# A change to a kernel

A Trainium2 kernel in raw Bass for eight cores. Each change is traced through the code before it is run; then its result is given, and at the end why.

## The inputs

From the reference program:

~~~python
kernel_name = 'mk_prb_d1_jaxref_2048_850e49'
def setup_inputs(seed: int = 0):
    np.random.seed(seed)
    _w = jnp.asarray
    def _L0_attn_setup():
        import jax, jax.numpy as jnp
        import numpy as np
        EMBED_DIM = 2048
        NUM_HEADS = 16
        HEAD_DIM = EMBED_DIM // NUM_HEADS
        KV_C = 512
        Q_C = 1536
        B, S = (2, 2048)
        SCALE = 1.0 / np.sqrt(HEAD_DIM)
        key = jax.random.key(seed)
        ks = jax.random.split(key, 6)
        init = lambda k, shape: jax.random.normal(k, shape, dtype=jnp.float32) / np.sqrt(shape[1])
        return {'x': jax.random.normal(ks[0], (B, S, EMBED_DIM), dtype=jnp.float32), 'w_dq': init(ks[1], (Q_C, EMBED_DIM)), 'w_uq': init(ks[2], (NUM_HEADS * HEAD_DIM, Q_C)), 'w_dkv': init(ks[3], (KV_C, EMBED_DIM)), 'w_ukv': init(ks[4], (2 * NUM_HEADS * HEAD_DIM, KV_C)), 'w_out': init(ks[5], (EMBED_DIM, EMBED_DIM))}
    _L0_attn_in = _L0_attn_setup()
    def _L0_ffn_setup():
        import jax, jax.numpy as jnp
        import numpy as np
        EPS = 1e-05
        def _weight_quant(w):
            scale = jnp.clip(jnp.mean(jnp.abs(w)), EPS, None)
            wq = jnp.clip(jnp.round(w / scale), -1.0, 1.0) * scale
            return w + jax.lax.stop_gradient(wq - w)
        def _act_quant(x):
            scale = 127.0 / jnp.clip(jnp.max(jnp.abs(x), axis=-1, keepdims=True), EPS, None)
            xq = jnp.clip(jnp.round(x * scale), -128.0, 127.0) / scale
            return x + jax.lax.stop_gradient(xq - x)
        def _bitlinear(x, w):
            return jnp.einsum('...i,oi->...o', _act_quant(x), _weight_quant(w))
        key = jax.random.key(seed)
        k1, k2, k3, k4 = jax.random.split(key, 4)
        d_model, d_ffn = (2048, 8192)
        B, S = (4, 2048)
        x = jax.random.normal(k1, (B, S, d_model), dtype=jnp.float32)
        w_gate = jax.random.normal(k2, (d_ffn, d_model), dtype=jnp.float32) * d_model ** (-0.5)
        w_up = jax.random.normal(k3, (d_ffn, d_model), dtype=jnp.float32) * d_model ** (-0.5)
        w_down = jax.random.normal(k4, (d_model, d_ffn), dtype=jnp.float32) * d_ffn ** (-0.5)
        return {'x': x, 'w_gate': w_gate, 'w_up': w_up, 'w_down': w_down}
    _L0_ffn_in = _L0_ffn_setup()
    _d = {
        "L0_attn_x": _L0_attn_in["x"],
        "L0_attn_w_dq": _L0_attn_in["w_dq"],
        "L0_attn_w_uq": _L0_attn_in["w_uq"],
        "L0_attn_w_dkv": _L0_attn_in["w_dkv"],
        "L0_attn_w_ukv": _L0_attn_in["w_ukv"],
        "L0_attn_w_out": _L0_attn_in["w_out"],
        "L0_ffn_w_gate": _L0_ffn_in["w_gate"],
        "L0_ffn_w_up": _L0_ffn_in["w_up"],
        "L0_ffn_w_down": _L0_ffn_in["w_down"],
    }
    _x0 = _d["L0_attn_x"]
    _d["L0_attn_x"] = jax.random.normal(jax.random.fold_in(jax.random.key(seed), 1), (2, 4096, 2048), dtype=_x0.dtype)
    del _x0
    return _d
~~~

## The kernel

This version passes the check below. Parts that the changes do not touch are left out, as marked.

~~~python
import math
import contextlib
import numpy as np
import ml_dtypes
import concourse.bass as bass
import concourse.mybir as mybir
from concourse.bass_utils import run_bass_kernel_spmd
F32 = mybir.dt.float32
BF16 = mybir.dt.bfloat16
F16 = mybir.dt.float16
I32 = mybir.dt.int32
I16 = mybir.dt.int16
AF = mybir.ActivationFunctionType
ALU = mybir.AluOpType
AX = mybir.AxisListType.X
NCORES = 8
D = 2048
FD = 16
QCD = 12
KVCD = 4
HN = 16
FF = 8192
FH = FF // 128
NK = 4096
NKC = 32
NT = 36
NQ = 1024
NQT = 8
SCALE = 1.0 / math.sqrt(128.0)
F16B = 1536.0
EPS = 1e-5
EXPB = -5.0
MASKED = -30000.0
KB = 1024
SB0 = 16512
NW = float(D) * FF
SWEEP = [(k // 4, k, k % 4, None) for k in (0, 4, 1, 5, 2, 6, 3, 7)]
SWEEP += [(1, k, 0, None) for k in (0, 1, 2, 3) + tuple(range(8, 20))]
SWEEP += [(None, k, 0, (k - 20) // 4) for k in range(20, NKC)]
assert len(SWEEP) == NT
def items_of(h):
    fl = [f for j in range(8) for f in (("k", h + 1, j), ("v", h + 1, j))] if h + 1 < HN else []
    return fl[:3] + [("o", h - 1, 0)] + fl[3:] if h >= 1 else fl
FIRST_ITEMS = [f for j in range(8) for f in (("k", 0, j), ("v", 0, j))]
ALL_ITEMS = FIRST_ITEMS + [f for h in range(HN) for f in items_of(h)] + [("o", HN - 1, 0)]
ITEM_NO = {f: i + 1 for i, f in enumerate(ALL_ITEMS)}
NITEM = len(ALL_ITEMS)
LAST_FILL = ITEM_NO["v", HN - 1, 7]
NU, NV, NS = 12, 80, 42
NG = 3 * FH - NU - NV - NS
V_FIRST, S_FIRST, G_FIRST = NU, NU + NV, NU + NV + NS
V_RING, S_RING = 4, 2
V_AFTER = (1, 2, 4, 5, 7, 8, 10, 11, 13, 14, 15)
S_AFTER = (3, 8, 14, 19, 25, 31)
XR = 6
FILL_AT = {1 + k * 35 // 30: (2 + k // 2, 2 * (k % 2)) for k in range(30)}
H_SLOT = [(p + 2) % 4 if p < 22 else p % 2 for p in range(FH // 2 - 2)]
H_USE = [1 + H_SLOT[:p].count(s) for p, s in enumerate(H_SLOT)]
H_PREV = [max([q for q in range(p) if H_SLOT[q] == s], default=None) for p, s in enumerate(H_SLOT)]
def h_place(n):
    return (n + 4) % FH
def build_nc():
    nc = bass.Bass("TRN2", target_bir_lowering=False)
    xk_d = nc.dram_tensor("xk", [NK, D], F32, kind="ExternalInput").ap()
    wdq_d = nc.dram_tensor("wdqt", [QCD, 128, D], F32, kind="ExternalInput").ap()
    wuq_d = nc.dram_tensor("wuqt", [FD, 128, 1536], F32, kind="ExternalInput").ap()
    wdkv_d = nc.dram_tensor("wdkvt", [KVCD, 128, D], F32, kind="ExternalInput").ap()
    wukv_d = nc.dram_tensor("wukvp", [4, 128, 2 * D], F32, kind="ExternalInput").ap()
    wo_d = nc.dram_tensor("wot", [FD, 128, D], F32, kind="ExternalInput").ap()
    wg_d = nc.dram_tensor("wgt", [FH, 128, D], F32, kind="ExternalInput").ap()
    wu_d = nc.dram_tensor("wut", [FH, 128, D], F32, kind="ExternalInput").ap()
    wd_d = nc.dram_tensor("wdt", [FH, 128, D], F32, kind="ExternalInput").ap()
    xot_d = nc.dram_tensor("xot", [FD, 128, NQ], F32, kind="ExternalInput").ap()
    masks_d = nc.dram_tensor("masks", [128, 128], BF16, kind="ExternalInput").ap()
    ident_d = nc.dram_tensor("identc", [128, 128], BF16, kind="ExternalInput").ap()
    cid_d = nc.dram_tensor("cidc", [1, 8], I32, kind="ExternalInput").ap()
    y_d = nc.dram_tensor("y", [D, NQ], F32, kind="ExternalOutput").ap()
    hs_d = nc.dram_tensor("hs", [FH // 2, 128, 2 * NQ], F32).ap()
    aos_d = nc.dram_tensor("aos", [FD, 128, NQ], BF16).ap()
    xqs_d = nc.dram_tensor("xqs", [NQT, 128, D], F16).ap()
    def at(name, shape, dt, kb):
        return nc.alloc_sbuf_tensor_at(name, shape, dt, offset=SB0 + int(kb * KB))
    identb = at("identb", [128, 128], BF16, 0)
    masksb = at("masksb", [128, 128], BF16, 206)
    qcur = tuple(at("qcur%d" % i, [128, NQ], BF16, 0.5 + 2 * i) for i in range(2))
    small = {}
    off = 4.5 * KB
    for name, shape, dt in (
            ("mv", [128, NKC, 2], F32), ("lnv", [128, NKC], F32), ("rstd", [128, NKC], F32),
            ("nbias", [128, NKC], F32), ("bst", [128, 2, 4, 6], F32), ("scq", [128, 8], F32),
            ("xnmax", [128, 8], F32), ("acc3", [128, 4], F32), ("thr", [128, 16], F32),
            ("sgs", [128, 8], F32),
            ("hlow", [128, 8], F32), ("vec", [128, 4, 8], F32), ("identf", [128, 128], F32), ("auxs", [128, 16], F32),
            ("cpool", [128, 4], F32), ("rcp", [128, 8], F32), ("onesf", [128, 128], F32), ("cids", [1, 16], I32)):
        small[name] = nc.alloc_sbuf_tensor_at(name, shape, dt, offset=SB0 + int(off))
        off += 4 * math.prod(shape[1:])
        off = (off + 31) // 32 * 32
    assert off <= 8 * KB, off
    mv, lnv, rstd, nbias, bst = (small["mv"], small["lnv"], small["rstd"], small["nbias"], small["bst"])
    scq, xnmax, acc3, thr = small["scq"], small["xnmax"], small["acc3"], small["thr"]
    sgs, hlow = small["sgs"], small["hlow"]
    vec, identf, auxs, cpool = small["vec"], small["identf"], small["auxs"], small["cpool"]
# ... lines 103 to 125 left out
    kg = at("kg", [128, 2, NK], BF16, 140)
    vg = at("vg", [128, 2, NKC, 130], BF16, 175.5)
    ptile = at("ptile", [128, 4, 512], BF16, 194)
    onrm = at("onrm", [128, 8, 128], BF16, 198)
    xqfm = at("xqfm", [128, NQT, FD, 128], F16, 108)
    tsum = at("tsum", [128, 3, 4, 8, 128], F16, 8)
    gst = at("gst", [128, 2, D], F32, 40)
# ... lines 133 to 161 left out
    pp = tuple(nc.alloc_psum_tensor("pp%d" % i, [128, 1024], F32) for i in range(4))
# ... lines 163 to 166 left out
    def sem(name):
        return stack.enter_context(nc.semaphore(name))
    c_id, c_in, c_set = sem("c_id"), sem("c_in"), sem("c_set")
    x_in = tuple(sem("x_in%d" % i) for i in range(XR))
    wk_in, wr_in = tuple(sem("wk_in%d" % i) for i in range(4)), tuple(sem("wr_in%d" % i) for i in range(5))
    wu_c = tuple(sem("wu_c%d" % i) for i in range(4))
# ... lines 173 to 206 left out
    def acc_col(k, half=0):
        return accTw[:, k // 64, 2 * (k % 64) + half:2 * (k % 64) + half + 1]
    def heads_out(bank_no):
        return pp[bank_no // 2].ap()[:, 512 * (bank_no % 2):512 * (bank_no % 2) + 387].rearrange(
            "p (b c) -> p b c", c=129)
    sums_out = (heads_out(0), heads_out(2)[:, 0:2, :], heads_out(1))
    onrm_out = (onrm[:, 0:3, :], onrm.ap().rearrange("p (a b) c -> p a b c", b=4)[:, :, 3, :], onrm[:, 4:7, :])
    def hq(n):
        n = h_place(n)
        part, first = (0, 0) if n < 34 else (1, 34) if n < 50 else (2, 50)
        return hqs[part][:, n - first, :]
    def gate_w(n, k):
        return tw[:, n % 2, 0, 8 * k:8 * k + 8, :]
    def up_w(n, k):
        return tw[:, n % 2, 1, 8 * k:8 * k + 8, :]
    def own(half, k):
        return xqfm[:, 4 * half:4 * half + 4, 8 * k:8 * k + 8, :]
    def hqint(n):
        n = h_place(n)
        part, first = (0, 0) if n < 34 else (1, 34) if n < 50 else (2, 50)
        return hqi[part][:, n - first, :]
    def sync_prog(e):
        e.dma_start(out=identb[:], in_=ident_d).then_inc(c_id, 16)
        for it in range(XR):
            e.dma_start(out=xrs[it][:], in_=xk_d[it * 128:(it + 1) * 128, :]).then_inc(x_in[it], 16)
        e.dma_start(out=masksb[:], in_=masks_d).then_inc(c_in, 16)
        e.dma_start(out=cids[0:1, 0:8], in_=cid_d).then_inc(c_in, 16)
        for it in range(XR, NKC):
            e.wait_ge(xn_s, it - XR + 1)
            e.dma_start(out=xrs[it % XR][:], in_=xk_d[it * 128:(it + 1) * 128, :]).then_inc(x_in[it % XR], 16)
        def load_own(it):
            if it < 2:
                e.wait_ge(xn_s, NKC - 5 + it)
            else:
                e.wait_ge(xqn_s, it - 1)
            e.dma_start(out=xo[:, it % 2, :], in_=xk_d[it * 128:(it + 1) * 128, :]).then_inc(xo_ld[it % 2], 16)
        def store_own(it):
            e.wait_ge(xt_v, 2 * (it + 1))
            e.dma_start(out=xqs_d[it], in_=xqf[:, it % 2, :, :].rearrange("p f c -> p (f c)")
                        ).then_inc(xqs_o[it % 2], 16)
        def load_sum(u):
            if u == 0:
                e.wait_ge(xn_s, NKC)
            elif u == 1:
                e.wait_ge(dkv_mm, NKC)
            elif u >= 3:
                e.wait_ge(p_u, u - 2)
            e.dma_start(out=usum[u % 3][:], in_=scale_blocks[u]).then_inc(p_in[u % 3], 16)
        load_own(0)
        load_own(1)
        for u in range(3):
            load_sum(u)
        load_own(2)
        load_own(3)
        load_sum(3)
        for it in range(4, NQT):
            load_own(it)
            store_own(it - 4)
            load_sum(it)
        for it in range(4, NQT):
            store_own(it)
            load_sum(it + 4)
        e.wait_ge(qp_mm, 2 * QCD)
        for b in range(NV):
            if b >= V_RING:
                e.wait_ge(p_v, 2 * (b - V_RING + 1))
            e.dma_start(out=svr[:, b % V_RING, :], in_=scale_blocks[V_FIRST + b]).then_inc(v_in[b % V_RING], 16)
        e.wait_ge(p_v, 2 * NV)
        e.wait_ge(xqs_o[0], 64)
        e.wait_ge(xqs_o[1], 64)
        e.dma_start(out=xqfm.ap().rearrange("p t f c -> p t (f c)"), in_=xqs_d.rearrange("t p c -> p t c")
                    ).then_inc(xqf_in, 16)
        e.wait_ge(kv_ev, LAST_FILL)
        for n in range(FH):
            if n in (2, 3):
                e.wait_ge(t0_v, 2 * n - 3)
            elif n >= 4:
                e.wait_ge(gt_s, n - 3)
            e.dma_start(out=gst[:, n % 2, :], in_=wg_d[n]).then_inc(gw_in[n % 2], 16)
            if n in (2, 3):
                e.wait_ge(t0_v, 2 * n - 2)
            elif n >= 4:
                e.wait_ge(ut_s, n - 3)
            e.dma_start(out=ust[:, n % 2, :], in_=wu_d[n]).then_inc(uw_in[n % 2], 16)
        def load_h(p):
            if p == 0:
                e.wait_ge(hs_o[0], 16 * 15)
                e.wait_ge(hs_o[1], 16 * 15)
                e.wait_ge(h_v, FH)
            elif p == 1:
                e.wait_ge(hx_t, 1)
                e.wait_ge(hm_v, FH)
            elif p in (2, 3):
                e.wait_ge(hq_v, 2 * (p - 1))
            else:
                e.wait_ge(hq_v, 2 * H_PREV[p] + 6)
            e.dma_start(out=hpair[H_SLOT[p]].ap().rearrange("p a c -> p (a c)"), in_=hs_d[p]
                        ).then_inc(hb_in[H_SLOT[p]], 16)
        def load_wd(m):
            if m == 0:
                e.wait_ge(m3, FH)
            if m >= 2:
                e.wait_ge(dt_s, m - 1)
            e.dma_start(out=dst[:, m % 2, :], in_=wd_d[m]).then_inc(d_in[m % 2], 16)
        for p in range(9):
            load_h(p)
        load_wd(0)
        load_wd(1)
        for p in range(9, 16):
            load_h(p)
        for b in range(16):
            if b < 14:
                load_h(16 + b)
            load_wd(b + 2)
        def load_y(oc):
            if oc == 0:
                e.wait_ge(d1_mm, 16)
                e.wait_ge(hq_v, FH)
                e.wait_ge(ao_o[0], 128)
                e.wait_ge(ao_o[1], 128)
            if oc >= 2:
                e.wait_ge(y_v, oc - 1)
            e.dma_start(out=xos[:, oc % 2, :], in_=xot_d[oc]).then_inc(xo_in[oc % 2], 16)
            e.dma_start(out=aoi[:, oc % 2, :], in_=aos_d[oc]).then_inc(ao_in[oc % 2], 16)
        load_wd(18)
        load_wd(19)
        load_y(0)
        load_y(1)
        load_wd(20)
        load_wd(21)
        load_y(2)
        load_y(3)
        for oc in range(4, FD):
            for m in range(22 + 4 * (oc - 4), min(26 + 4 * (oc - 4), FH)):
                load_wd(m)
            load_y(oc)
        e.wait_ge(y_v, FD + 1)
        e.dma_start(out=y_d[128 * (FD - 1):128 * FD, 512:1024], in_=hst[:, 3, 512:1024]).then_inc(y_l, 16)
        for s in range(4):
            e.wait_ge(y_o[s], 64)
        e.wait_ge(y_l, 16)
    def pool_prog(e):
        for cc in range(KVCD):
            e.wait_ge(x_in[cc], 16)
            e.dma_start(out=wdkv[:, cc, :, :].rearrange("p f c -> p (f c)"), in_=wdkv_d[cc]).then_inc(wk_in[cc], 16)
        def load_query_weight(n):
            if n < 5:
                e.wait_ge(xn_s, 20 + 2 * n)
            else:
                e.wait_ge(qp_mm, 2 * (n - 4))
            if n < QCD:
                e.dma_start(out=wring[n % 5][:], in_=wdq_d[n]).then_inc(wr_in[n % 5], 16)
            else:
                e.dma_start(out=wring[n % 5][:, 0:1536], in_=wuq_d[n - QCD]).then_inc(wr_in[n % 5], 16)
        def load_kv_weight(p):
            e.dma_start(out=wukv[:, p, :, :, :].rearrange("p u g c -> p (u g c)"), in_=wukv_d[p]).then_inc(wu_c[p], 16)
        for n in range(QCD + FD):
            load_query_weight(n)
            if n == 10:
                e.wait_ge(xn_s, NKC)
                load_kv_weight(0)
        e.wait_ge(qp_mm, 2 * (QCD + FD))
        e.wait_ge(p_u, NU)
        e.wait_ge(xqn_s, NQT)
        for b in range(NS):
            if b >= S_RING:
                e.wait_ge(p_s, 2 * (b - S_RING + 1))
            e.dma_start(out=ssr[:, b % S_RING, :], in_=scale_blocks[S_FIRST + b]).then_inc(s_in[b % S_RING], 16)
            if b in (2, 4, 6):
                load_kv_weight(b // 2)
        e.wait_ge(pv_mm, NT * HN)
        for j in range(2):
            e.dma_start(out=sgb[:, j, :], in_=scale_blocks[G_FIRST + j]).then_inc(pg_in[j], 16)
        for n in range(1, FH + 1):
            if n + 1 < NG:
                e.wait_ge(p_g, n)
                e.dma_start(out=sgb[:, (n + 1) % 2, :], in_=scale_blocks[G_FIRST + n + 1]).then_inc(pg_in[(n + 1) % 2], 16)
            if n == NG + 2:
                e.wait_ge(p_g, NG)
                for oc in range(4):
                    e.dma_start(out=wob[:, oc, :, :].rearrange("p f c -> p (f c)"), in_=wo_d[oc]).then_inc(wo_in[oc], 16)
            e.wait_ge(h_v, n)
            if n % 2 == 0 and n <= FH - 4:
                s = (n // 2 - 1) % 2
                e.dma_start(out=hs_d[n // 2 - 1], in_=hst[:, 2 * s:2 * s + 2, :].rearrange("p a c -> p (a c)")
                            ).then_inc(hs_o[s], 16)
        e.wait_ge(hm_v, FH)
        for oc in range(4, 6):
            e.dma_start(out=wob[:, oc, :, :].rearrange("p f c -> p (f c)"), in_=wo_d[oc]).then_inc(wo_in[oc], 16)
        for oc in range(FD):
            e.wait_ge(ao_v, oc + 1)
            e.dma_start(out=aos_d[oc], in_=aob[:, oc % 2, :]).then_inc(ao_o[oc % 2], 16)
            if oc + 6 < FD:
                e.dma_start(out=wob[:, oc % 6, :, :].rearrange("p f c -> p (f c)"), in_=wo_d[oc + 6]
                            ).then_inc(wo_in[oc % 6], 16)
        for oc in range(FD - 1):
            e.wait_ge(y_v, oc + 1)
            e.dma_start(out=y_d[oc * 128:(oc + 1) * 128, :], in_=hst[:, oc % 4, :]).then_inc(y_o[oc % 4], 16)
        e.wait_ge(y_v, FD)
        e.dma_start(out=y_d[128 * (FD - 1):128 * FD, 0:512], in_=hst[:, 3, 0:512]).then_inc(y_o[3], 16)
        for s in range(4):
            e.wait_ge(y_o[s], 64)
        e.wait_ge(y_l, 16)
    def act_prog(e):
        def dkv_evac(d):
            gi, cc = divmod(d, KVCD)
            e.wait_ge(dkv_mm, d + 1)
            e.activation(out=ckv[:, cc, gi * 512:(gi + 1) * 512], in_=banks[cc], func=AF.Identity).then_inc(dkv_s, 1)
        def abs_full(k, buf, ready, n, done):
            e.wait_ge(ready, n)
            e.activation(out=buf, in_=buf, func=AF.Abs, accum_out=acc_col(k)).then_inc(done, 1)
        e.wait_ge(c_set, 5)
        e.activation(out=auxs[:, 15:16], in_=cpool[:, 0:1], func=AF.Exp)
        for i in range(NKC + 1):
            if i < NKC:
                e.wait_ge(bn_v, i + 1)
                e.activation(out=lnv[:, i:i + 1], in_=mv[:, i, 1:2], func=AF.Ln, bias=EPS).then_inc(ll_s, 1)
                e.wait_ge(ll_s, i + 1)
                e.activation(out=rstd[:, i:i + 1], in_=lnv[:, i:i + 1], func=AF.Exp, scale=-0.5).then_inc(ls_s, 1)
            if i < 3 or i >= 4:
                j = i if i < 3 else i - 1
                e.wait_ge(nb_v, j + 1)
                if j >= 3:
                    e.wait_ge(tp_mm, 2 * (j - 2))
                e.activation(out=xntb[:, j % 3, :], in_=xrs[j % XR][:], func=AF.Identity, scale=rstd[:, j:j + 1],
                             bias=nbias[:, j:j + 1]).then_inc(xn_s, 1)
                if j >= 5:
                    dkv_evac(j - 5)
        for d in range(NKC - 5, NKC):
            dkv_evac(d)
        for it in range(NQT):
            c = slice(it, it + 1)
            e.wait_ge(xo_ld[it % 2], 16 * (it // 2 + 1))
            if it >= 1:
                e.wait_ge(xqr_s, it)
            e.activation(out=xnq[:], in_=xo[:, it % 2, :], func=AF.Identity, scale=rstd[:, c], bias=nbias[:, c]
                         ).then_inc(xqn_s, 1)
            e.wait_ge(xq_sc, it + 1)
            if it >= 1:
                e.wait_ge(xq_v, it)
            e.activation(out=xqi[:], in_=xnq[:], func=AF.Identity, scale=scq[:, c]).then_inc(xqr_s, 1)
            if it >= 1:
                abs_full(it - 1, usum[(it - 1) % 3][:], p_in[(it - 1) % 3], 16 * ((it - 1) // 3 + 1), p_u)
        for u in range(NQT - 1, NU):
            abs_full(u, usum[u % 3][:], p_in[u % 3], 16 * (u // 3 + 1), p_u)
        def abs_half(i):
            b, half = divmod(i, 2)
            e.wait_ge(s_in[b % S_RING], 16 * (b // S_RING + 1))
            buf = ssr[:, b % S_RING, 1024 * half:1024 * half + 1024]
            e.activation(out=buf, in_=buf, func=AF.Abs, accum_out=acc_col(S_FIRST + b, half)).then_inc(p_s, 1)
        pk = 0
        for h in range(HN):
            for t in range(NT):
                n = NT * h + t
                q0 = 128 * SWEEP[t][2]
                e.wait_ge(sc_mm, n + 1)
                if n >= 4:
                    e.wait_ge(pv_mm, n - 3)
                e.activation(out=ptile[:, n % 4, q0:512], in_=banks[3 + n % 3][:, q0:512], func=AF.Exp, scale=SCALE,
                             bias=EXPB).then_inc(ex_s, 1)
                if t in S_AFTER and pk < 2 * NS:
                    abs_half(pk)
                    pk += 1
        assert pk == 2 * NS
        e.wait_ge(pv_mm, NT * HN)
        def h_abs(n):
            e.wait_ge(h_v, n + 1)
            e.activation(out=gs[:, n % 2, :], in_=hst[:, n % 4, :], func=AF.Abs).then_inc(ha_s, 1)
        for st in range(FH + 1):
            if st >= 2:
                h_abs(st - 2)
            if st < FH:
                e.wait_ge(m1, st + 1)
                if st >= 2:
                    e.wait_ge(c11_v, st - 1)
                e.activation(out=p1s[:, st % 2, :], in_=banks[6 + st % 2], func=AF.Identity).then_inc(s1_s, 1)
                e.wait_ge(m7, st + 1)
                if st >= 1:
                    e.wait_ge(c22_v, st)
                e.activation(out=p7s[:], in_=banks[4 + st % 2], func=AF.Identity).then_inc(s7_s, 1)
            if 1 <= st < NG + 1:
                n = st - 1
                abs_full(G_FIRST + n, sgb[:, n % 2, :], pg_in[n % 2], 16 * (n // 2 + 1), p_g)
            if st >= 1:
                n = st - 1
                e.wait_ge(gs_v, 2 * n + 2)
                e.activation(out=gs[:, n % 2, :], in_=gs[:, n % 2, :], func=AF.Silu).then_inc(si_s, 1)
            if st < FH:
                e.wait_ge(m6, st + 1)
                if st >= 1:
# ... lines 497 to 504 left out
                             ).then_inc(gt_s, 1)
                e.wait_ge(uw_in[n % 2], 16 * (n // 2 + 1))
                e.wait_ge(m4, n - 1)
                e.wait_ge(ws1_v, n - 1)
                e.activation(out=twi[:, n % 2, 1, :], in_=ust[:, n % 2, :], func=AF.Identity, scale=thr[:, 1:2]
                             ).then_inc(ut_s, 1)
        h_abs(FH - 1)
        def hq_float(s):
            n = (s - 4) % FH
            e.wait_ge(hq_v, s + 1)
            e.activation(out=hq(n), in_=hqint(n), func=AF.Identity).then_inc(hq_s, 1)
        def tern_wd(m, out):
            e.wait_ge(d_in[m % 2], 16 * (m // 2 + 1))
            e.wait_ge(sd_v, 4)
            e.activation(out=out, in_=dst[:, m % 2, :], func=AF.Identity, scale=thr[:, 2:3]).then_inc(dt_s, 1)
        for s in range(36):
            hq_float(s)
            if s in (29, 31):
                tern_wd((s - 29) // 2, td1i[:, (s - 29) // 2, :])
        for b in range(16):
            if b >= 2:
                e.wait_ge(d1_mm, b - 1)
                tern_wd(b, td1i[:, b % 2, :])
            if b < 14:
                hq_float(36 + 2 * b)
                hq_float(37 + 2 * b)
        e.wait_ge(op_mm, 2 * FD)
        for m in range(16, FH):
            if m >= 22:
                e.wait_ge(d2_mm, m - 21)
            tern_wd(m, td2i[:, (m - 16) % 6, :])
    def dve_prog(e):
        e.wait_ge(c_id, 16)
        e.memset(cpool[:, 0:1], EPS).then_inc(c_set, 1)
        e.memset(cpool[:, 1:2], EXPB).then_inc(c_set, 1)
        e.memset(onesf[:], 1.0).then_inc(c_set, 1)
        e.tensor_copy(out=identf[:], in_=identb[:]).then_inc(c_set, 1)
        e.memset(accTw[:], 0.0).then_inc(c_set, 1)
        for i in range(NKC + 3):
            if i < NKC:
                e.wait_ge(x_in[i % XR], 16 * (i // XR + 1))
                for c in range(4):
                    b = e.bn_stats(out=bst[:, i % 2, c, :], in_=xrs[i % XR][:, 512 * c:512 * c + 512])
                b.then_inc(bq_v, 1)
                e.wait_ge(bq_v, i + 1)
                e.bn_aggr(out=mv[:, i, :], in_=bst[:, i % 2, :, :].rearrange("p c s -> p (c s)")).then_inc(bn_v, 1)
            if i < 3 or 4 <= i <= NKC:
                j = i if i < 3 else i - 1
                e.wait_ge(ls_s, j + 1)
                e.scalar_tensor_tensor(out=nbias[:, j:j + 1], in0=mv[:, j, 0:1], scalar=-1.0, in1=rstd[:, j:j + 1],
                                       op0=ALU.mult, op1=ALU.mult).then_inc(nb_v, 1)
            if i >= 3:
                j = i - 3
                gi, sl = divmod(j, 4)
                if gi >= 4 and sl == 0:
                    e.wait_ge(dkv_mm, 4 * (gi - 1))
                for half in range(2):
                    e.wait_ge(tp_mm, 2 * j + half + 1)
                    cols = slice(512 * (gi % 2) + 128 * sl, 512 * (gi % 2) + 128 * sl + 128)
                    dst_x = xnofm[:, 8 * half:8 * half + 8, cols] if gi < 2 else \
                        xnf[:, gi % 2, 8 * half:8 * half + 8, 128 * sl:128 * sl + 128]
                    e.tensor_copy(out=dst_x, in_=tbanks[2 * (j % 2) + half].rearrange("p (f c) -> p f c", c=128)
                                  ).then_inc(tp_v, 1)
        def own_scale(it):
            c = slice(it, it + 1)
            e.wait_ge(xqn_s, it + 1)
            e.reduce_max(out=xnmax[:, c], in_=xnq[:], axis=AX, apply_absolute_value=True).then_inc(xqm_v, 1)
            e.wait_ge(xqm_v, 3 * it + 1)
            e.tensor_scalar(out=xnmax[:, c], in0=xnmax[:, c], scalar1=EPS, scalar2=None, op0=ALU.max).then_inc(xqm_v, 1)
            e.wait_ge(xqm_v, 3 * it + 2)
            e.tensor_scalar(out=scq[:, c], in0=xnmax[:, c], scalar1=1.0 / 127.0, scalar2=None,
                            op0=ALU.mult).then_inc(xqm_v, 1)
            e.wait_ge(xqm_v, 3 * it + 3)
            e.reciprocal(out=scq[:, c], in_=scq[:, c]).then_inc(xq_sc, 1)
        def own_round(it):
            e.wait_ge(xqr_s, it + 1)
            if it >= 1:
                e.wait_ge(xt_mm, 2 * it)
            e.tensor_copy(out=xqt[:], in_=xqi[:]).then_inc(xq_v, 1)
        def own_evac(it):
            if it >= 2:
                e.wait_ge(xqs_o[it % 2], 16 * (it // 2))
            for half in range(2):
                e.wait_ge(xt_mm, 2 * it + half + 1)
                e.tensor_copy(out=xqf[:, it % 2, 8 * half:8 * half + 8, :],
                              in_=tbanks[2 * (it % 2) + half].rearrange("p (f c) -> p f c", c=128)).then_inc(xt_v, 1)
        def q_evac(n, half):
            e.wait_ge(qp_mm, 2 * n + half + 1)
            dst_q = qcfm[:, n, half * 512:(half + 1) * 512] if n < QCD else \
                qfm[:, n - QCD, half * 512:(half + 1) * 512]
            e.tensor_copy(out=dst_q, in_=banks[(2 * n + half) % 4]).then_inc(qp_ev, 1)
        for n in range(QCD):
            if 1 <= n < NQT + 1:
                own_scale(n - 1)
            q_evac(n, 0)
            if 1 <= n < NQT + 1:
                own_round(n - 1)
            q_evac(n, 1)
            if 3 <= n < NQT + 3:
                own_evac(n - 3)
        for n in range(QCD, QCD + FD):
            q_evac(n, 0)
            q_evac(n, 1)
        def abs_half(i):
            b, half = divmod(i, 2)
            e.wait_ge(v_in[b % V_RING], 16 * (b // V_RING + 1))
            e.reduce_sum(out=acc_col(V_FIRST + b, half), in_=svr[:, b % V_RING, 1024 * half:1024 * half + 1024],
                         axis=AX, apply_absolute_value=True).then_inc(p_v, 1)
        def item_evac(f, bank_no):
            kind, i, j = f
            e.wait_ge(kv_mm, ITEM_NO[f])
            if kind == "k":
                e.tensor_copy(out=kg[:, i % 2, j * 512:(j + 1) * 512], in_=banks[bank_no]).then_inc(kv_ev, 1)
            elif kind == "v":
                e.tensor_copy(out=vg[:, i % 2, 4 * j:4 * j + 4, 0:128],
                              in_=banks[bank_no].rearrange("p (j c) -> p j c", c=128)).then_inc(kv_ev, 1)
            else:
                e.tensor_copy(out=otall[:, i, :], in_=obank if bank_no == 3 else tbanks[bank_no - 4]
                              ).then_inc(kv_ev, 1)
        def q_copy(h):
            if h >= 2:
                e.wait_ge(sc_mm, NT * (h - 1))
            e.tensor_copy(out=qcur[h % 2][:], in_=qfm[:, h, :]).then_inc(qc_v, 1)
        def normalise(h):
            e.wait_ge(pv_mm, NT * (h + 1))
            if h >= 1:
                e.wait_ge(kv_mm, ITEM_NO["o", h - 1, 0])
                e.wait_ge(nr_v, 3 * h)
            cols = (rcp[:, 0:3], rcp[:, 3:5], rcp[:, 5:8])
            for g in range(3):
                e.reciprocal(out=cols[g].unsqueeze(2), in_=sums_out[g][:, :, 128:129]).then_inc(rc_v, 1)
            for g in range(3):
                e.wait_ge(rc_v, 3 * h + g + 1)
                e.tensor_tensor(out=onrm_out[g], in0=sums_out[g][:, :, 0:128],
                                in1=cols[g].unsqueeze(2).to_broadcast([128, 2 if g == 1 else 3, 128]), op=ALU.mult
                                ).then_inc(nr_v, 1)
        def tern_first(n, gu):
            e.wait_ge((gw_in, uw_in)[gu][n], 16)
            e.tensor_scalar(out=twi[:, n, gu, :], in0=(gst, ust)[gu][:, n, :], scalar1=thr[:, gu:gu + 1],
                            scalar2=None, op0=ALU.mult).then_inc(t0_v, 1)
            e.wait_ge(t0_v, 2 * n + gu + 1)
            e.tensor_scalar(out=tw[:, n, gu, :, :].rearrange("p f c -> p (f c)"), in0=twi[:, n, gu, :],
                            scalar1=-1.0, scalar2=1.0, op0=ALU.max, op1=ALU.min).then_inc((tg_v, tu_v)[gu], 1)
        def clip_gate(n):
            e.wait_ge(gt_s, n - 1)
            e.tensor_scalar(out=tw[:, n % 2, 0, :, :].rearrange("p f c -> p (f c)"), in0=twi[:, n % 2, 0, :],
                            scalar1=-1.0, scalar2=1.0, op0=ALU.max, op1=ALU.min).then_inc(tg_v, 1)
        def clip_up(n):
            e.wait_ge(ut_s, n - 1)
            e.tensor_scalar(out=tw[:, n % 2, 1, :, :].rearrange("p f c -> p (f c)"), in0=twi[:, n % 2, 1, :],
                            scalar1=-1.0, scalar2=1.0, op0=ALU.max, op1=ALU.min).then_inc(tu_v, 1)
        def s3_sum(n):
            e.wait_ge(tg_v, n + 1)
            e.wait_ge(tu_v, n + 1)
            if n >= 1:
                e.wait_ge(m7, n)
            e.tensor_tensor(out=ws[:, 2, :, :], in0=gate_w(n, 0), in1=up_w(n, 0), op=ALU.subtract).then_inc(ws3_v, 1)
        def s2_sum(n):
            e.wait_ge(ws3_v, n + 1)
            if n >= 1:
                e.wait_ge(m6, n)
                e.wait_ge(ws4_v, n)
            e.tensor_tensor(out=ws[:, 1, :, :], in0=up_w(n, 1), in1=ws[:, 2, :, :], op=ALU.subtract).then_inc(ws2_v, 1)
        def s1_sum(n):
            if n >= 1:
                e.wait_ge(m5, n)
            e.tensor_tensor(out=ws[:, 0, :, :], in0=up_w(n, 0), in1=up_w(n, 1), op=ALU.add).then_inc(ws1_v, 1)
        def s4_sum(n):
            e.wait_ge(ws2_v, n + 1)
            if n >= 1:
                e.wait_ge(m3, n)
            e.tensor_tensor(out=ws[:, 3, :, :], in0=gate_w(n, 1), in1=ws[:, 1, :, :], op=ALU.subtract).then_inc(ws4_v, 1)
        def gate_first(n):
            e.wait_ge(m2, n + 1)
            e.wait_ge(s1_s, n + 1)
            if n >= 2:
                e.wait_ge(hm_v, n - 1)
            e.tensor_tensor(out=gs[:, n % 2, 0:512], in0=banks[n % 2], in1=p1s[:, n % 2, :], op=ALU.add
                            ).then_inc(c11_v, 1)
        def gate_scale(n, half):
            if half == 0:
                e.wait_ge(c11_v, n + 1)
                e.tensor_tensor(out=gs[:, n % 2, 0:512], in0=gs[:, n % 2, 0:512], in1=sgrow[:, 0:512], op=ALU.mult
                                ).then_inc(gs_v, 1)
            else:
                e.wait_ge(m3, n + 1)
                e.tensor_tensor(out=gs[:, n % 2, 512:1024], in0=banks[6 + n % 2], in1=sgrow[:, 512:1024], op=ALU.mult
                                ).then_inc(gs_v, 1)
        def up_second(n):
            e.wait_ge(m5, n + 1)
            e.wait_ge(s7_s, n + 1)
            if n >= 4:
                e.wait_ge(hs_o[n // 2 % 2], 16 * (n // 4))
                e.wait_ge(ha_s, n - 3)
            e.tensor_tensor(out=hst[:, n % 4, 512:1024], in0=banks[6 + n % 2], in1=p7s[:], op=ALU.add
                            ).then_inc(c22_v, 1)
        def up_first(n):
            e.wait_ge(m4, n + 1)
            e.wait_ge(sq_s, n + 1)
            e.tensor_tensor(out=hst[:, n % 4, 0:512], in0=banks[4 + n % 2], in1=qsn[:], op=ALU.add
                            ).then_inc(c21_v, 1)
        def hidden(n):
            e.wait_ge(si_s, n + 1)
            e.wait_ge(c21_v, n + 1)
            e.wait_ge(c22_v, n + 1)
            e.tensor_tensor(out=hst[:, n % 4, :], in0=hst[:, n % 4, :], in1=gs[:, n % 2, :], op=ALU.mult
                            ).then_inc(h_v, 1)
        def largest(n):
            e.wait_ge(ha_s, n + 1)
            if n == 0:
                e.tensor_copy(out=hmx[:], in_=gs[:, 0, :]).then_inc(hm_v, 1)
            else:
                e.wait_ge(hm_v, n)
                e.tensor_tensor(out=hmx[:], in0=gs[:, n % 2, :], in1=hmx[:], op=ALU.max).then_inc(hm_v, 1)
# ... lines 719 to 735 left out
        def weight_scales():
            e.wait_ge(p_u, NU)
            e.wait_ge(p_v, 2 * NV)
            e.wait_ge(p_s, 2 * NS)
            for mi in range(2):
                e.reduce_sum(out=acc3[:, mi:mi + 1], in_=accTw[:, mi, :], axis=AX).then_inc(sc_v, 1)
            e.wait_ge(sc_t, 1)
            e.tensor_copy(out=auxs[0:1, 4:6], in_=banks[7][0:1, 0:2]).then_inc(sc_v, 1)
# ... lines 744 to 768 left out
        e.wait_ge(xqs_o[1], 64)
        e.wait_ge(p_u, NU)
        e.memset(vg.ap().rearrange("p a j c -> p (a j) c")[:, :, 128:129], 1.0).then_inc(vo_v, 1)
        q_copy(0)
# ... lines 773 to 775 left out
        for h in range(HN):
            if h >= 1:
                normalise(h - 1)
            for i, f in enumerate(items_of(h)):
                item_evac(f, 6 + ITEM_NO[f] % 2)
                if i == 4:
                    q_copy(h + 1)
                if i in V_AFTER and pk < 2 * NV:
                    abs_half(pk)
                    pk += 1
# ... lines 786 to 828 left out
        def ao_evac(oc):
            e.wait_ge(op_mm, 2 * oc + 2)
            if oc >= 2:
                e.wait_ge(ao_o[oc % 2], 16 * (oc // 2))
            e.tensor_copy(out=aob[:, oc % 2, :], in_=pp[(oc + 1) % 2][:]).then_inc(ao_v, 1)
        def hq_round(s):
            n = (s - 4) % FH
            p, half = divmod(n, 2)
            if s >= 4:
                e.wait_ge(hb_in[H_SLOT[p]], 16 * H_USE[p])
            src = hst[:, s, :] if s < 4 else hpair[H_SLOT[p]][:, half, :]
            if s == 34:
                e.wait_ge(op_mm, 2 * FD)
            if s == 62:
                e.wait_ge(ao_o[0], 128)
                e.wait_ge(ao_o[1], 128)
            e.tensor_tensor(out=hqint(n), in0=src, in1=qrow[:], op=ALU.mult).then_inc(hq_v, 1)
        def clip_wd(m, out, src):
            e.wait_ge(dt_s, m + 1)
            e.tensor_scalar(out=out, in0=src, scalar1=-1.0, scalar2=1.0, op0=ALU.max, op1=ALU.min).then_inc(dq_v, 1)
        def clip1(b):
            clip_wd(b, td1[:, b % 2, :, :, :].rearrange("p f o c -> p (f o c)"), td1i[:, b % 2, :])
        def clip2(m):
            sl = (m - 16) % 6
            clip_wd(m, td2[:, sl, :, :].rearrange("p f c -> p (f c)"), td2i[:, sl, :])
# ... lines 854 to 903 left out
        def y_pre(oc):
            e.wait_ge(xo_in[oc % 2], 16 * (oc // 2 + 1))
            e.wait_ge(ao_in[oc % 2], 16 * (oc // 2 + 1))
            e.tensor_tensor(out=xos[:, oc % 2, :], in0=xos[:, oc % 2, :], in1=aoi[:, oc % 2, :], op=ALU.add
                            ).then_inc(yx_v, 1)
        def y_scale(oc):
            if oc < 4:
                e.wait_ge(d1_mm, 16)
                e.wait_ge(hq_v, FH)
            else:
                e.wait_ge(d2_mm, 4 * (oc - 3))
                e.wait_ge(y_o[oc % 4], 16 * (oc // 4))
            e.tensor_tensor(out=hst[:, oc % 4, :], in0=pp[oc % 4][:], in1=drow[:], op=ALU.mult).then_inc(ym_v, 1)
        def y_add(oc):
            e.wait_ge(ym_v, oc + 1)
            e.wait_ge(yx_v, oc + 1)
            e.tensor_tensor(out=hst[:, oc % 4, :], in0=hst[:, oc % 4, :], in1=xos[:, oc % 2, :], op=ALU.add
                            ).then_inc(y_v, 1)
        def y_last(half):
            c = slice(512 * half, 512 * half + 512)
            e.wait_ge(d2_mm, 4 * (FD - 5) + half + 1)
            if half == 0:
                e.wait_ge(y_o[3], 48)
                e.wait_ge(yx_v, FD)
            e.tensor_tensor(out=hst[:, 3, c], in0=pp[3][:, c], in1=drow[:, c], op=ALU.mult).then_inc(ym_v, 1)
            e.wait_ge(ym_v, FD + half)
            e.tensor_tensor(out=hst[:, 3, c], in0=hst[:, 3, c], in1=xos[:, 1, c], op=ALU.add).then_inc(y_v, 1)
# ... lines 931 to 955 left out
    def pe_prog(e):
        e.wait_ge(c_id, 16)
        for i in range(NKC + 4):
            if i < NKC:
                e.wait_ge(xn_s, i + 1)
                for half in range(2):
                    if i >= 2:
                        e.wait_ge(tp_v, 2 * (i - 2) + half + 1)
                    for f in range(8):
                        fc = 8 * half + f
                        mm = e.transpose(out=tbanks[2 * (i % 2) + half][:, f * 128:(f + 1) * 128],
                                         in_=xntb[:, i % 3, fc * 128:(fc + 1) * 128], identity=identb[:])
                    mm.then_inc(tp_mm, 1)
            if i >= 4:
                gi, cc = divmod(i - 4, KVCD)
                if cc == 0:
                    e.wait_ge(tp_v, 8 * (gi + 1))
                if gi >= 1:
                    e.wait_ge(dkv_s, 4 * (gi - 1) + cc + 1)
                for fc in range(FD):
                    if gi == 0 and fc == 0:
                        e.wait_ge(wk_in[cc], 16)
                    rhs = xnofm[:, fc, 512 * gi:512 * gi + 512] if gi < 2 else xnf[:, gi % 2, fc, :]
                    mm = e.matmul(out=banks[cc], lhsT=wdkv[:, cc, fc, :], rhs=rhs,
                                  start=(fc == 0), stop=(fc == FD - 1))
                mm.then_inc(dkv_mm, 1)
        def own_transpose(it):
            e.wait_ge(xq_v, it + 1)
            for half in range(2):
                if it >= 2:
                    e.wait_ge(xt_v, 2 * (it - 2) + half + 1)
                for f in range(8):
                    fc = 8 * half + f
                    mm = e.transpose(out=tbanks[2 * (it % 2) + half][:, f * 128:(f + 1) * 128],
                                     in_=xqt[:, fc * 128:(fc + 1) * 128], identity=identb[:])
                mm.then_inc(xt_mm, 1)
        e.wait_ge(tp_v, 2 * NKC)
        for n in range(QCD + FD):
            e.wait_ge(wr_in[n % 5], 16 * (n // 5 + 1))
            nch = FD if n < QCD else QCD
            if n == QCD:
                e.wait_ge(qp_ev, 2 * QCD)
            for half in range(2):
                i = 2 * n + half
                if i >= 4:
                    e.wait_ge(qp_ev, i - 3)
                else:
                    e.wait_ge(dkv_s, NKC - 3 + i)
                src = xnofm if n < QCD else qcfm
                for fc in range(nch):
                    mm = e.matmul(out=banks[i % 4], lhsT=wring[n % 5][:, fc * 128:(fc + 1) * 128],
                                  rhs=src[:, fc, half * 512:(half + 1) * 512],
                                  start=(fc == 0), stop=(fc == nch - 1))
                mm.then_inc(qp_mm, 1)
            if 2 <= n < NQT + 2:
                own_transpose(n - 2)
        e.wait_ge(xt_v, 2 * NQT)
        e.wait_ge(c_in, 32)
        qsel, zsel = [], []
        for i in range(3):
            r = e.alloc_register("qsel%d" % i)
            e.reg_load(r, cids[0:1, i:i + 1])
            qsel.append(e.snap(r, donate=True, min_val=0, max_val=512))
            r = e.alloc_register("zsel%d" % i)
            e.reg_load(r, cids[0:1, 3 + i:4 + i])
            zsel.append(e.snap(r, donate=True, min_val=0, max_val=129))
        e.wait_ge(qp_ev, 2 * (QCD + FD))
        def fill_mm(f, bank_no, lo, hi):
            kind, i, j = f
            if kind == "o":
                if lo == 0:
                    e.wait_ge(nr_v, 3 * (i + 1))
                out = obank if bank_no == 3 else tbanks[bank_no - 4]
                for u in range(2 * lo, 2 * hi):
                    mm = e.transpose(out=out[:, 128 * u:128 * u + 128], in_=onrm[:, u, :], identity=identb[:])
            else:
                bank = banks[bank_no]
                cols = slice(128 * (i % 4), 128 * (i % 4) + 128)
                if i % 4 == 0 and j == 0 and kind == "k" and lo == 0:
                    e.wait_ge(wu_c[i // 4], 16)
                for u in range(lo, hi):
                    if kind == "k":
                        mm = e.matmul(out=bank, lhsT=wukv[:, i // 4, u, 0, cols],
                                      rhs=ckv[:, u, j * 512:(j + 1) * 512], start=(u == 0), stop=(u == 3))
                    else:
                        for cc in range(KVCD):
                            mm = e.matmul(out=bank[:, 128 * u:128 * u + 128],
                                          lhsT=ckv[:, cc, (4 * j + u) * 128:(4 * j + u + 1) * 128],
                                          rhs=wukv[:, i // 4, cc, 1, cols],
                                          start=(cc == 0), stop=(cc == 3))
            if hi == 4:
                mm.then_inc(kv_mm, 1)
        for i, f in enumerate(FIRST_ITEMS):
            if i >= 4:
                e.wait_ge(kv_ev, i - 3)
            fill_mm(f, 4 + i % 4, 0, 4)
        def score(n):
            h, t = divmod(n, NT)
            half, key, b0, slot = SWEEP[t]
            if n >= 3:
                e.wait_ge(ex_s, n - 2)
            e.wait_ge(kv_ev, len(FIRST_ITEMS) if h == 0 else ITEM_NO["k", h, key // 4])
# ... lines 1058 to 1070 left out
        def out_block(half, slot, b):
            if slot is None:
                return sums_out[1][:, half, :] if b == 3 else sums_out[2 * half][:, b, :]
            if b < 3:
                return pp[0].ap()[:, 129 * b:129 * b + 513 + 128][:, bass.ds(qsel[slot], 129)]
            return pp[1].ap()[:, 0:258][:, bass.ds(zsel[slot], 129)]
        def weigh(n):
            h, t = divmod(n, NT)
            half, key, b0, slot = SWEEP[t]
            e.wait_ge(ex_s, n + 1)
            if h >= 1 and t < 2:
                e.wait_ge(nr_v, 3 * (h - 1) + 2 + t)
            if h >= 1:
# ... lines 1084 to 1086 left out
            for b in range(b0, 4):
                mm = e.matmul(out=out_block(half, slot, b), lhsT=ptile[:, n % 4, 128 * b:128 * b + 128],
                              rhs=vg[:, h % 2, key, 0:129], start=(t == 0 and b in (0, 3)) or (t == 1 and b == 0),
                              stop=(t == NT - 1), skip_group_check=True)
            mm.then_inc(pv_mm, 1)
# ... lines 1092 to 1131 left out
        def product(bank_no, weights, tokens, start, done):
            for fc in range(8):
                mm = e.matmul(out=banks[bank_no], lhsT=weights[:, fc, :], rhs=tokens[:, :, fc, :],
                              start=(start and fc == 0), stop=(fc == 7), skip_group_check=True)
            mm.then_inc(done, 1)
        def prod1(n):
            e.wait_ge(tg_v, n + 1)
            if n >= 2:
                e.wait_ge(gs_v, 2 * n - 2)
            product(6 + n % 2, gate_w(n, 0), own(0, 0), True, m1)
        def prod7(n):
            e.wait_ge(ws3_v, n + 1)
            if n >= 2:
                e.wait_ge(c21_v, n - 1)
            product(4 + n % 2, ws[:, 2, :, :], own(1, 0), True, m7)
        def prod3(n):
            e.wait_ge(ws4_v, n + 1)
            e.wait_ge(c22_v, n + 1)
            product(6 + n % 2, ws[:, 3, :, :], own(1, 1), False, m3)
        def prod6(n):
            e.wait_ge(ws2_v, n + 1)
            e.wait_ge(s1_s, n + 1)
            product(6 + n % 2, ws[:, 1, :, :], tsum[:, 1, :, :, :], False, m6)
        def prod2(n):
            if n >= 2:
                e.wait_ge(c11_v, n - 1)
            product(n % 2, gate_w(n, 1), own(0, 1), True, m2)
        def prod4(n):
            e.wait_ge(tu_v, n + 1)
            e.wait_ge(s7_s, n + 1)
            product(4 + n % 2, up_w(n, 1), tsum[:, 2, :, :, :], False, m4)
        def prod5(n):
            e.wait_ge(ws1_v, n + 1)
            e.wait_ge(sq_s, n + 1)
            product(6 + n % 2, ws[:, 0, :, :], tsum[:, 0, :, :, :], False, m5)
# ... lines 1167 to 1181 left out
        def out_half(oc, half):
            for ic in range(FD):
                mm = e.matmul(out=banks[2 * ((oc + 1) % 2) + half], lhsT=wob[:, oc % 6, ic, :],
                              rhs=otall[:, ic, half * 512:(half + 1) * 512],
                              start=(ic == 0), stop=(ic == FD - 1))
            mm.then_inc(op_mm, 1)
        def out_proj(oc):
            e.wait_ge(wo_in[oc % 6], 16 * (oc // 6 + 1))
            if oc >= 2:
                e.wait_ge(ao_v, oc - 1)
            out_half(oc, 0)
            out_half(oc, 1)
# ... lines 1194 to 1247 left out
        for half in range(2):
            for hc in range(FH):
                m = FH - 4 + hc // 16
                if half == 0 and hc % 16 == 0:
                    e.wait_ge(dq_v, m + 1)
                mm = e.matmul(out=banks[6 + half], lhsT=td2[:, (m - 16) % 6, hc % 16, :],
# ... lines 1254 to 1257 left out
        def _(e):
            sync_prog(nc.sync)
        @block.vector
        def _(e):
            dve_prog(nc.vector)
        @block.scalar
        def _(e):
            act_prog(nc.scalar)
        @block.tensor
        def _(e):
            pe_prog(nc.tensor)
        @block.gpsimd
        def _(e):
            pool_prog(nc.gpsimd)
    stack.close()
    return nc
_BF = ml_dtypes.bfloat16
def halves_of(c):
    return (c // 4, c % 4), (c // 4, 7 - c % 4)
def _consts():
    masks = np.where(np.arange(128)[None, :] >= np.arange(128)[:, None], 0.0, MASKED).astype(_BF)
    ident = np.eye(128, dtype=np.float32).astype(_BF)
    return masks, ident
# ... lines 1281 to 1285 left out
    def out_major(w, rows):
        t = np.asarray(w, np.float32).reshape(rows // 128, 128, -1, 128)
        return np.ascontiguousarray(t.transpose(0, 3, 2, 1)).reshape(rows // 128, 128, -1)
# ... lines 1289 to 1320 left out
~~~

## The check

Each version is built for the chip and then run in the instruction-level simulator with its race detector on. The run must end, and the outputs must be finite and agree with the reference within bounds. A version can fail by a data race, a semaphore race, a deadlock, NaN or inf, wrong values, a read of memory that it has not written, or a refusal by the build. The simulator fills memory that was never written with NaN and refuses most reads of bytes that still belong to an earlier tile.

## Change 1, to the kernel above

~~~diff
--- before.py
+++ after.py
@@ -53,6 +53,8 @@
 V_AFTER = (1, 2, 4, 5, 7, 8, 10, 11, 13, 14, 15)
 S_AFTER = (3, 8, 14, 19, 25, 31)
 XR = 6
+LAG = 7
+OWN_AT = [1 + 3 * it // 2 for it in range(8)]
 FILL_AT = {1 + k * 35 // 30: (2 + k // 2, 2 * (k % 2)) for k in range(30)}
 H_SLOT = [(p + 2) % 4 if p < 22 else p % 2 for p in range(FH // 2 - 2)]
 H_USE = [1 + H_SLOT[:p].count(s) for p, s in enumerate(H_SLOT)]
@@ -258,14 +260,14 @@
             load_sum(u)
         load_own(2)
         load_own(3)
-        load_sum(3)
         for it in range(4, NQT):
             load_own(it)
             store_own(it - 4)
-            load_sum(it)
         for it in range(4, NQT):
+            load_sum(it - 1)
             store_own(it)
-            load_sum(it + 4)
+        for u in range(7, NU):
+            load_sum(u)
         e.wait_ge(qp_mm, 2 * QCD)
         for b in range(NV):
             if b >= V_RING:
@@ -347,7 +349,8 @@
         e.wait_ge(y_l, 16)
     def pool_prog(e):
         for cc in range(KVCD):
-            e.wait_ge(x_in[cc], 16)
+            if cc == 0:
+                e.wait_ge(x_in[3], 16)
             e.dma_start(out=wdkv[:, cc, :, :].rearrange("p f c -> p (f c)"), in_=wdkv_d[cc]).then_inc(wk_in[cc], 16)
         def load_query_weight(n):
             if n < 5:
@@ -372,8 +375,8 @@
             if b >= S_RING:
                 e.wait_ge(p_s, 2 * (b - S_RING + 1))
             e.dma_start(out=ssr[:, b % S_RING, :], in_=scale_blocks[S_FIRST + b]).then_inc(s_in[b % S_RING], 16)
-            if b in (2, 4, 6):
-                load_kv_weight(b // 2)
+            if b in (4, 14, 24):
+                load_kv_weight(1 + b // 10)
         e.wait_ge(pv_mm, NT * HN)
         for j in range(2):
             e.dma_start(out=sgb[:, j, :], in_=scale_blocks[G_FIRST + j]).then_inc(pg_in[j], 16)
@@ -423,15 +426,15 @@
                 e.activation(out=lnv[:, i:i + 1], in_=mv[:, i, 1:2], func=AF.Ln, bias=EPS).then_inc(ll_s, 1)
                 e.wait_ge(ll_s, i + 1)
                 e.activation(out=rstd[:, i:i + 1], in_=lnv[:, i:i + 1], func=AF.Exp, scale=-0.5).then_inc(ls_s, 1)
-            if i < 3 or i >= 4:
-                j = i if i < 3 else i - 1
+            if i != LAG:
+                j = i if i < LAG else i - 1
                 e.wait_ge(nb_v, j + 1)
                 if j >= 3:
                     e.wait_ge(tp_mm, 2 * (j - 2))
                 e.activation(out=xntb[:, j % 3, :], in_=xrs[j % XR][:], func=AF.Identity, scale=rstd[:, j:j + 1],
                              bias=nbias[:, j:j + 1]).then_inc(xn_s, 1)
-                if j >= 5:
-                    dkv_evac(j - 5)
+            if i >= 6:
+                dkv_evac(i - 6)
         for d in range(NKC - 5, NKC):
             dkv_evac(d)
         for it in range(NQT):
@@ -445,9 +448,9 @@
             if it >= 1:
                 e.wait_ge(xq_v, it)
             e.activation(out=xqi[:], in_=xnq[:], func=AF.Identity, scale=scq[:, c]).then_inc(xqr_s, 1)
-            if it >= 1:
+            if 1 <= it < 4:
                 abs_full(it - 1, usum[(it - 1) % 3][:], p_in[(it - 1) % 3], 16 * ((it - 1) // 3 + 1), p_u)
-        for u in range(NQT - 1, NU):
+        for u in range(3, NU):
             abs_full(u, usum[u % 3][:], p_in[u % 3], 16 * (u // 3 + 1), p_u)
         def abs_half(i):
             b, half = divmod(i, 2)
@@ -548,8 +551,8 @@
                 b.then_inc(bq_v, 1)
                 e.wait_ge(bq_v, i + 1)
                 e.bn_aggr(out=mv[:, i, :], in_=bst[:, i % 2, :, :].rearrange("p c s -> p (c s)")).then_inc(bn_v, 1)
-            if i < 3 or 4 <= i <= NKC:
-                j = i if i < 3 else i - 1
+            if i != LAG and i <= NKC:
+                j = i if i < LAG else i - 1
                 e.wait_ge(ls_s, j + 1)
                 e.scalar_tensor_tensor(out=nbias[:, j:j + 1], in0=mv[:, j, 0:1], scalar=-1.0, in1=rstd[:, j:j + 1],
                                        op0=ALU.mult, op1=ALU.mult).then_inc(nb_v, 1)
@@ -594,17 +597,19 @@
                 qfm[:, n - QCD, half * 512:(half + 1) * 512]
             e.tensor_copy(out=dst_q, in_=banks[(2 * n + half) % 4]).then_inc(qp_ev, 1)
         for n in range(QCD):
-            if 1 <= n < NQT + 1:
-                own_scale(n - 1)
+            if n in OWN_AT:
+                own_scale(OWN_AT.index(n))
             q_evac(n, 0)
-            if 1 <= n < NQT + 1:
-                own_round(n - 1)
+            if n in OWN_AT:
+                own_round(OWN_AT.index(n))
             q_evac(n, 1)
-            if 3 <= n < NQT + 3:
-                own_evac(n - 3)
+            if n - 2 in OWN_AT:
+                own_evac(OWN_AT.index(n - 2))
         for n in range(QCD, QCD + FD):
             q_evac(n, 0)
             q_evac(n, 1)
+            if n - 2 in OWN_AT:
+                own_evac(OWN_AT.index(n - 2))
         def abs_half(i):
             b, half = divmod(i, 2)
             e.wait_ge(v_in[b % V_RING], 16 * (b // V_RING + 1))
@@ -1007,8 +1012,8 @@
                                   rhs=src[:, fc, half * 512:(half + 1) * 512],
                                   start=(fc == 0), stop=(fc == nch - 1))
                 mm.then_inc(qp_mm, 1)
-            if 2 <= n < NQT + 2:
-                own_transpose(n - 2)
+            if n - 1 in OWN_AT:
+                own_transpose(OWN_AT.index(n - 1))
         e.wait_ge(xt_v, 2 * NQT)
         e.wait_ge(c_in, 32)
         qsel, zsel = [], []
~~~

### Trace

1. The hunks, in order.
 - New constants `LAG = 7` and `OWN_AT`.
 - Sync: `load_sum` moves behind the first four `store_own` calls. It touches usum slots u%3, `p_in`, `p_u`, xo, xqf.
 - Pool: the four wdkv loads wait once, on x_in[3]. The kv weight loads move from b = 2, 4, 6 to b = 4, 14, 24.
 - Act: the normalise lag starts at i = 7 instead of 3, with `dkv_evac(i - 6)`. Three weight sums stay inside the own loop and nine follow it.
 - DVE: nbias follows the same lag. Own scale, round and evac are placed by `OWN_AT`, and evacs may fall in the second query loop.
 - PE: `own_transpose` is placed by `OWN_AT`.

2. `1 + 3 * it // 2` parses as 1 + ((3·it)//2), so OWN_AT = 1, 2, 4, 5, 7, 8, 10, 11. Scale and round run at those n, all below QCD = 12. Transposes run at n = 2, 3, 5, 6, 8, 9, 11, 12, inside the 28-trip PE loop. Evacs run at n = 3, 4, 6, 7, 9, 10 in the first DVE loop and at 12, 13 in the second. Each index occurs once, so `xt_v` ends at 16 and `xq_v` at 8.

3. Lag coverage on Act: j = 0..6 at i = 0..6, nothing at i = 7, j = 7..31 at i = 8..32. DVE has the same set under `i != LAG and i <= NKC`. `dkv_evac` takes 0 at i = 6 through 26 at i = 32, and the following loop does 27..31. All 32 are done once.

4. Does removing the early lag make a cycle? At i = 3 DVE issues bn 3, then nbias 3 waits ls_s 4. Act reaches rstd 3 after bn_v 4, which precedes nbias. Act xn 3 waits tp_mm 2, from PE transpose 0, which needs only xn_s 1. At i = 5, xn 5 waits tp_mm 6; PE transpose 2 waits tp_v 1 and 2, evacuated by DVE at i = 3. At i = 6, xn 6 waits tp_mm 8; transpose 3 needs the evac of block 1, from DVE i = 4. Act then waits dkv_mm 1; that product needs tp_v 8, the evac of block 3 at DVE i = 6, after nbias 6, whose ls_s 7 precedes it on Act. The chain runs.

5. At i = 7 Act only makes rstd 7 and evacuates dkv 1. PE trip 5 needs xn_s 6, already given. At i = 8, nbias 7 finds ls_s 8, xn 7 needs tp_mm 10 (transpose 4), and dkv_mm 3 comes from PE trip 6 with xn_s 7. From there the order is the old one. The last trip, i = 32, has nbias 31 with ls_s 32 and xn 31 with tp_mm 58.

6. Can xntb or bst be overwritten early? xntb[j%3] waits 2(j-2), exactly both halves of block j-3. For bst, bn_stats 9 reuses the slot of aggregate 7; DVE waited ls_s 8 at i = 8, which follows bn_v 8 through Act. bn_stats 7 and 8 follow the ls_s 6 and ls_s 7 waits. Both reuses are ordered by waits, not by queue order.

7. wdkv loads: three waits, on x_in[0..2], disappear. They guarded loads into xrs slots 0..2, while the writes go to wdkv. Those loads are issued before xrs[3] without waiting on wdkv, and their data must survive until Act reads it, long after wk_in could fire. Overlap would already destroy it. Readers of wdkv still wait wk_in[cc]. x_in[3] cannot get its second increment until xn_s 4, after its first 16 were consumed.

8. The own pipeline, first trips. DVE n = 2: own_round(1) waits xt_mm 2, transpose 0 at the end of PE n = 2. That trip's products wait qp_ev 1 and 2, from n = 0; its xq_v 1 came at DVE n = 1. No loop. At n = 5, round 3 waits xt_mm 6, PE n = 5, whose products need qp_ev 7 and 8, from n = 3. At n = 8, round 5 waits xt_mm 10; PE n = 8 needs qp_ev 14 and xt_v 6, both from DVE n = 6.

9. The last trips. Round 7 at n = 11 waits xt_mm 14, from PE n = 11, which needs qp_ev 20 and xt_v 10 (evac 4 at n = 9). Then q_evac(11,1) gives qp_ev 24, releasing PE n = 12. Transpose 7 at the end of n = 12 waits xt_v 11 and 12, evac 5 at n = 10. Evac 6 follows both q_evac(12) calls, evac 7 those of 13; PE n = 13 needs only qp_ev 23 and 24. The xqt rewrite still waits for the previous transpose.

10. Does Sync starve an evac? Evac 2 needs store 0, behind load_own(4) (xqn_s 3). Evac 4 needs store 2, behind load_own(6) (xqn_s 5). Evac 5 needs store 3, behind load_own(7) (xqn_s 6), reached by DVE n = 8. Evac 6 needs store 4, behind load_sum(3), p_u 1, given by Act at it = 1. Evac 7 needs store 5, behind load_sum(4), p_u 2, at Act it = 2.

11. Weight sums. Inside the own loop Act consumes u = 0, 1, 2, all loaded before load_own(2). Sums 3..11 follow the own loop. load_sum(6) waits p_u 4, the sum of u = 3, whose load is three places earlier. Store 7 follows. Loads 7..11 wait p_u 5..9, each the release of its slot. No sum that Act needs before xqn 8 is queued behind a later store. p_u totals 12.

12. kv weights: `1 + b // 10` gives 1, 2, 3. b = 4 waits p_s 6, one head of six halves. b = 14 waits p_s 26, in head 4. b = 24 waits p_s 46, in head 7. They are needed for fills of heads 4, 8 and 12, made during heads 3, 7 and 11. For the last, Act must reach four halves into head 7, which needs nothing from part 3. PE waits wu_c at `i % 4 == 0`. Later issue only strengthens the guards on the destination.

13. New neighbours: q_evac(12,0) now writes qfm[:,0] before transpose 7 has read xqt, and evacs 6 and 7 write xqf after qfm writes begin. Stores from xqf were already unordered with the qfm writes before, so an overlap of those two would have raced. The addresses of xqt and qfm are in left-out lines; only qfm[:,0] could meet xqt, since q_evac(13) waits qp_mm 27, issued behind transpose 7, and the Trainium skill says matmuls complete in program order on TensorE. No printed line shows that overlap.

14. PE's `e.wait_ge(xt_v, 2 * NQT)` still separates the transposes from fills into banks 4 to 7. svr loads still follow store 7's xt_v 16 and qp_mm 24, and DVE keeps the waits on xqs_o[1] and p_u before the vg memset. No operand form is new.

15. No fault follows from the printed lines. The riskiest new access is PE's late read of xqt at n = 12 beside the first qfm write, whose addresses are unseen. For the ring reuse, `e.wait_ge(xqs_o[it % 2], 16 * (it // 2))` closes the late xqf writes. The forecast is a pass, with an unseen overlap giving a data race as the remaining risk.

Verdict before the run: it passes the check (chance of passing: 83 in 100).

### Result

The version passed the check. It also gave the right result on a Trainium2 chip.

## Why change 1 passed

A near version deadlocked:

~~~text
DeadlockException: Deadlock detected!
simulate(): machine quiescent with 5 timeline(s) still parked — deadlock:
  Core 0: ACT waits for PE, PE waits for DVE, DVE waits for ACT.
  Core 0: ACT is stuck at I-5796 (EventSemaphore, just before kernel.py:417): dkv_mm (Sem130) is 0 and must be >= 1. PE I-9933 (Matmult, kernel.py:984) would add 1, but comes 17 instructions after I-9916, where PE is stuck; 31 more instructions would add to it.
[cut]
~~~

From that version to this one:

~~~diff
--- before.py
+++ after.py
@@ -434,6 +434,6 @@
                 e.activation(out=xntb[:, j % 3, :], in_=xrs[j % XR][:], func=AF.Identity, scale=rstd[:, j:j + 1],
                              bias=nbias[:, j:j + 1]).then_inc(xn_s, 1)
-                if j >= 5:
-                    dkv_evac(j - 5)
+            if i >= 6:
+                dkv_evac(i - 6)
         for d in range(NKC - 5, NKC):
             dkv_evac(d)
~~~

The tightest place is the new lag. Until i = 7 ScalarE no longer skips a block, so at i = 5 it already does j = 5. The near version had `if j >= 5:` and `dkv_evac(j - 5)`, so it waited for dkv_mm 1 at i = 5, before rstd 6.

That count comes from PE trip 4, behind `e.wait_ge(tp_v, 8 * (gi + 1))`, which asks for 8. VectorE gives it by evacuating block 3 at i = 6, after nbias 6, whose `e.wait_ge(ls_s, j + 1)` needs 7. Only ScalarE's rstd 6, at i = 6, raises ls_s to 7.

The message fits: ACT waits for PE, PE for DVE, DVE for ACT, and dkv_mm is 0. PE's I-9916 is likely the tp_v wait: with the wk_in wait and 16 matmuls behind it, the last is 17 instructions later, I-9933. The part of the message shown does not name the VectorE wait; in that loop ls_s is the only count from ScalarE that VectorE waits for, and with ScalarE held at i = 5 it stands at 6, so the wait is for ls_s 7.

Here `if i >= 6:` with `dkv_evac(i - 6)` puts the wait after rstd 6 and xn 6, so nbias 6, the evacuation of block 3 and the product can finish. In the passing kernel before the change the skip at i = 3 put j = 5 at i = 6, so there too the wait for dkv_mm 1 came after rstd 6. The message shows the rule: an engine held at a wait issues nothing behind it, as PE's I-9933 cannot run while PE is stuck at I-9916.

The trace in hindsight. The forecast was right. Step 4 decided it: it followed "dkv_mm 1" to "tp_v 8", to "nbias 6, whose ls_s 7 precedes it on Act", which is the chain that locked in the near version. Step 5 rightly carries it past i = 7.

Step 13 rested on left-out addresses of xqt and qfm and left an overlap open; the simulator pass reports no race there. Step 7 also argued about wdkv and xrs without their addresses. The right result on the chip agrees but does not by itself prove those orders.

To carry over. When a software-pipeline lag between engines is moved, recompute at which trip each in-order engine meets each wait, and check that what the other engines need for that count is issued on this engine before the wait, especially for the first product of the pipeline.
